# A change to a kernel

A Trainium2 kernel in Tile. Each change is traced through the code before it is run; then its result is given, and at the end why.

## The inputs

From the reference program:

~~~python
kernel_name = 'mk_conv_preact_d2_conv_nhwc128_39c7fb'
~~~

The reference program's inputs, by name, type and shape:

~~~text
x: float32 [4, 128, 128, 128]
L0_conv_off_w: float32 [2, 3, 3, 64, 18]
L0_conv_off_b: float32 [2, 18]
L0_conv_dw_w: float32 [2, 3, 3, 1, 576]
L0_conv_dw_b: float32 [2, 576]
L0_conv_pw_w: float32 [2, 1, 1, 576, 64]
L0_conv_pw_b: float32 [2, 64]
L1_conv_in_proj_w: float32 [2, 128, 512]
L1_conv_conv_w: float32 [2, 256, 1, 4]
L1_conv_conv_b: float32 [2, 256]
L1_conv_x_proj_w: float32 [2, 256, 40]
L1_conv_dt_proj_w: float32 [2, 8, 256]
L1_conv_dt_proj_b: float32 [2, 256]
L1_conv_A_log: float32 [2, 256, 16]
L1_conv_D_param: float32 [2, 256]
L1_conv_out_proj_w: float32 [2, 256, 128]
~~~

## The kernel

This version passes the check below. Lines that stand in the diff are not repeated here, as marked.

~~~python
# ... lines 1 to 4 stand in the diff
from concourse.masks import make_identity
from concourse._compat import with_exitstack
F32 = mybir.dt.float32
I32 = mybir.dt.int32
AF = mybir.ActivationFunctionType
ALU = mybir.AluOpType
PSUM = bass.MemoryType.PSUM
DRAM = bass.MemoryType.DRAM
P = 128
G = 2
CG = 64
NT = 9
RB = 8
SR = 4
TB = SR * P
NL = 2
NC = 2
NS = 16
NQ = 4
# ... lines 24 to 29 stand in the diff
    pm = ps.tile([P, 512], F32, tag="t", name=f"pm_{name}")
    nc.tensor.matmul(pm[:, 0:1], gavg, mv[:, 0:1], start=True, stop=True)
    gm = pool.tile([P, 1], F32, tag="gn_m", name=f"gm_{name}")
    nc.vector.tensor_copy(gm, pm[:, 0:1])
    d = pool.tile([P, 1], F32, tag="gn_d", name=f"gd_{name}")
    nc.vector.tensor_tensor(d, mv[:, 0:1], gm, ALU.subtract)
    q = pool.tile([P, 1], F32, tag="gn_q", name=f"gq_{name}")
    nc.vector.scalar_tensor_tensor(q, d, d, mv[:, 1:2], op0=ALU.mult, op1=ALU.add)
    pv = ps.tile([P, 512], F32, tag="t", name=f"pv_{name}")
    nc.tensor.matmul(pv[:, 0:1], gavg, q, start=True, stop=True)
    v = pool.tile([P, 1], F32, tag="gn_v", name=f"gv_{name}")
    nc.vector.tensor_scalar(v, pv[:, 0:1], eps, None, ALU.add)
    s = pool.tile([P, 1], F32, tag="gn_s", name=f"gs_{name}")
    nc.scalar.activation(s, v, AF.Sqrt)
    scale = pool.tile([P, 1], F32, tag=f"gn_scale_{name}", name=f"scale_{name}")
    nc.vector.reciprocal(scale, s)
    bias = pool.tile([P, 1], F32, tag=f"gn_bias_{name}", name=f"bias_{name}")
    nc.vector.scalar_tensor_tensor(bias, gm, -1.0, scale, op0=ALU.mult, op1=ALU.mult)
    return scale, bias
@with_exitstack
def block_kernel(ctx: ExitStack, tc: tile.TileContext, a: dict, out: bass.AP):
    nc = tc.nc
    x = a["x"]
    B, H, W, C = x.shape
    assert W == P and C == P and H % RB == 0
    NBLK = H // RB
    HP, WP = H + 2, W + 2
    const = ctx.enter_context(tc.tile_pool(name="const", bufs=1))
    dram = ctx.enter_context(tc.tile_pool(name="dram", bufs=1, space=DRAM))
    ident = const.tile([P, P], F32, name="ident")
    make_identity(nc, ident)
    def load(name, shape, src=None):
        t = const.tile(shape, F32, name=f"c_{name}")
        nc.sync.dma_start(t, a[name] if src is None else src)
        return t
    gavg = load("gavg", [P, P])
    x1 = [dram.tile([P, H * W], F32, name=f"x1_{b}") for b in range(B)]
    gn2 = []
# ... lines 68 to 273 stand in the diff
        pbc = l1.enter_context(tc.tile_pool(name="l1bc", bufs=3))
        pd = l1.enter_context(tc.tile_pool(name="l1d", bufs=3, space=DRAM))
        ps = l1.enter_context(tc.tile_pool(name="l1ps", bufs=4, space=PSUM))
        psy = l1.enter_context(tc.tile_pool(name="l1psy", bufs=2, space=PSUM))
        def loadw(name, shape):
            t = cw.tile(shape, F32, name=f"w_{name}")
            nc.sync.dma_start(t, a[name])
            return t
        inw = loadw("inw", [P, NL, 4 * P])
        cvw = loadw("cvw", [P, NL, NC, DCONV])
        cvb = loadw("cvb", [P, NL, NC])
        xpw = loadw("xpw", [P, NL, NC, XP])
        dtw = loadw("dtw", [DTR, NL, NC * P])
        dtb = loadw("dtb", [P, NL, NC])
        alog = loadw("alog", [P, NL, NC, NS])
        dpar = loadw("dpar", [P, NL, NC])
        ow = loadw("ow", [P, NL, NC, P])
        aneg = cw.tile([P, NL, NC, NS], F32, name="aneg")
        nc.scalar.activation(aneg, alog, AF.Exp)
        nc.vector.tensor_scalar(aneg, aneg, -1.0, None, ALU.mult)
        ddiag = cw.tile([P, NL, NC, P], F32, name="ddiag")
        for l in range(NL):
            for c in range(NC):
                nc.vector.tensor_scalar(ddiag[:, l, c, :], ident, dpar[:, l, c : c + 1], None, ALU.mult)
        NDA = 3
        das = [cw.tile([P, NQ, SR, P], F32, name=f"da{i}") for i in range(NDA)]
        for t in das:
            nc.vector.memset(t, 0.0)
        n_da = [0]
        NB = B * H // SR
        def pre(st, l):
            blk = st["blk"]
            nm = f"{blk}_{l}"
            if l == 0:
                b, off = divmod(blk * TB, H * W)
                st["x1t"] = p2.tile([P, TB], F32, tag="x1t", name=f"x1t_{nm}", bufs=4)
                nc.sync.dma_start(st["x1t"], x1[b][:, off : off + TB])
                h = p2.tile([P, TB], F32, tag="h0", name=f"h0_{nm}")
                scale, bias = gn2[b]
                nc.scalar.activation(h, st["x1t"], AF.Identity, scale=scale, bias=bias)
            else:
                h = st["h"]
            cv = p2.tile([P, NC, SR, P], F32, tag="cv", name=f"cv_{nm}", bufs=1)
            for c in range(NC):
                px = ps.tile([P, TB], F32, tag="t", name=f"pu_{nm}_{c}")
                nc.tensor.matmul(px, inw[:, l, c * P : (c + 1) * P], h, start=True, stop=True)
                raw = p2.tile([P, SR, DCONV - 1 + P], F32, tag="raw", name=f"raw_{nm}_{c}", bufs=4)
                nc.gpsimd.memset(raw[:, :, 0 : DCONV - 1], 0.0)
                nc.scalar.copy(raw[:, :, DCONV - 1 :], px.rearrange("p (s t) -> p s t", s=SR))
                for j in range(DCONV):
                    v = raw[:, :, j : j + P]
                    wj = cvw[:, l, c, j : j + 1]
                    if j == 0:
                        nc.vector.tensor_scalar(cv[:, c], v, wj, cvb[:, l, c : c + 1], ALU.mult, ALU.add)
                    else:
                        nc.vector.scalar_tensor_tensor(cv[:, c], v, wj, cv[:, c], op0=ALU.mult, op1=ALU.add)
            u = p2.tile([P, NC, TB], F32, tag="u", name=f"u_{nm}")
            nc.scalar.activation(u, cv.rearrange("p c s t -> p c (s t)"), AF.Silu)
            g = p2.tile([P, NC, TB], F32, tag="g", name=f"g_{nm}")
            for c in range(NC):
                px = ps.tile([P, TB], F32, tag="t", name=f"pr_{nm}_{c}")
                nc.tensor.matmul(px, inw[:, l, (NC + c) * P : (NC + c + 1) * P], h, start=True, stop=True)
                tc.keep_in_program_order(nc.scalar.activation(g[:, c], px, AF.Silu))
            pdb = ps.tile([P, TB], F32, tag="t", name=f"pdb_{nm}")
            for c in range(NC):
                nc.tensor.matmul(pdb[0:XP], xpw[:, l, c, :], u[:, c], start=(c == 0), stop=(c == NC - 1))
            dbl = p2.tile([XP, TB], F32, tag="dbl", name=f"dbl_{nm}")
            nc.scalar.copy(dbl, pdb[0:XP])
            bcd = pd.tile([2 * NS, TB], F32, tag="bcd", name=f"bcd_{nm}")
            nc.sync.dma_start(bcd, dbl[DTR:XP, :])
            e = p2.tile([P, NC, TB], F32, tag="e", name=f"e_{nm}")
            de = p2.tile([P, NC, TB], F32, tag="de", name=f"de_{nm}")
            for c in range(NC):
                pdt = ps.tile([P, TB], F32, tag="t", name=f"pdt_{nm}_{c}")
                nc.tensor.matmul(pdt, dtw[:, l, c * P : (c + 1) * P], dbl[0:DTR, :], start=True, stop=True)
                bias = dtb[:, l, c : c + 1]
                nc.scalar.activation(e[:, c], pdt, AF.Abs, bias=bias)
                nc.scalar.activation(de[:, c], pdt, AF.Relu, bias=bias)
            nc.scalar.activation(e, e, AF.Exp, scale=-1.0)
            ln = p2.tile([P, NC, TB], F32, tag="ln", name=f"ln_{nm}", bufs=1)
            nc.scalar.activation(ln, e, AF.Ln, bias=1.0)
            w1 = p2.tile([P, NC, TB], F32, tag="w1", name=f"w1_{nm}", bufs=1)
            nc.gpsimd.tensor_scalar(w1, e, 1.0, 1.0, ALU.add, ALU.subtract)
            nc.gpsimd.tensor_tensor(e, e, w1, ALU.subtract)
            nc.gpsimd.tensor_tensor(e, e, ln, ALU.add)
            nc.gpsimd.tensor_tensor(de, de, e, ALU.add)
            du = p2.tile([P, NC, TB], F32, tag="du", name=f"du_{nm}")
            nc.gpsimd.tensor_tensor(du, de, u, ALU.mult)
            st.update(u=u, g=g, delta=de, du=du, bcd=bcd)
        def main(st, l):
            blk = st["blk"]
            nm = f"{blk}_{l}"
            ys = []
            for c in range(NC):
                y = psy.tile([P, TB], F32, tag=f"y{c}", name=f"y_{nm}_{c}")
                nc.tensor.matmul(y, ddiag[:, l, c, :], st["u"][:, c], start=True, stop=False)
                ys.append(y)
            for q in range(NS // NQ):
                bc = []
                for w in range(2):
                    t = pbc.tile([P, NQ, TB], F32, tag=f"bc{w}", name=f"bc{w}_{nm}_{q}")
                    n0 = w * NS + q * NQ
                    nc.sync.dma_start(t, st["bcd"][n0 : n0 + NQ, :].partition_broadcast(P))
                    bc.append(t)
                for c in range(NC):
                    da = das[n_da[0] % NDA]
                    n_da[0] += 1
                    dv = st["delta"][:, c].rearrange("p (s t) -> p s t", s=SR)
                    for n in range(NQ):
                        s = q * NQ + n
                        nc.scalar.activation(
                            da[:, n, :, 1:], dv[:, :, 1:], AF.Exp, scale=aneg[:, l, c, s : s + 1]
                        )
                    hs = p2.tile([P, NQ, TB], F32, tag="hs", name=f"hs_{nm}_{q}_{c}", bufs=3)
                    nc.vector.tensor_tensor(
                        hs, st["du"][:, c].unsqueeze(1).to_broadcast([P, NQ, TB]), bc[0], ALU.mult
                    )
                    hf = hs.rearrange("p n t -> p (n t)")
                    nc.vector.tensor_tensor_scan(
                        hf, da.rearrange("p n s t -> p (n s t)"), hf, 0.0, ALU.mult, ALU.add
                    )
                    nc.vector.tensor_tensor(hs, hs, bc[1], ALU.mult)
                    for n in range(NQ):
                        nc.tensor.matmul(
                            ys[c], ident, hs[:, n, :], start=False, stop=(q == NS // NQ - 1 and n == NQ - 1)
                        )
            ygs = []
            for c in range(NC):
                yg = p2.tile([P, TB], F32, tag=f"yg{c}", name=f"yg_{nm}_{c}", bufs=1)
                nc.vector.tensor_tensor(yg, ys[c], st["g"][:, c], ALU.mult)
                ygs.append(yg)
            po = ps.tile([P, TB], F32, tag="t", name=f"pout_{nm}")
            if l < NL - 1:
                for c in range(NC):
                    nc.tensor.matmul(po, ow[:, l, c, :], ygs[c], start=(c == 0), stop=(c == NC - 1))
                h = p2.tile([P, TB], F32, tag="h1", name=f"h1_{nm}", bufs=3)
                nc.scalar.copy(h, po)
                st["h"] = h
            else:
                for i in range(SR):
                    o = po[:, i * P : (i + 1) * P]
                    nc.tensor.matmul(o, st["x1t"][:, i * P : (i + 1) * P], ident, start=True, stop=False)
                    for c in range(NC):
                        nc.tensor.matmul(
                            o, ygs[c][:, i * P : (i + 1) * P], ow[:, l, c, :], start=False, stop=(c == NC - 1)
                        )
                ot = p2.tile([P, SR, P], F32, tag="ot", name=f"ot_{nm}")
                nc.scalar.copy(ot.rearrange("p r c -> p (r c)"), po)
                b, row = divmod(blk * SR, H)
                nc.sync.dma_start(out[b, row : row + SR].rearrange("r w c -> w r c"), ot)
        jobs = []
        for i in range(0, NB, 2):
            sts = [{"blk": blk} for blk in range(i, min(i + 2, NB))]
            jobs += [(st, l) for l in range(NL) for st in sts]
        pre(*jobs[0])
        for i, job in enumerate(jobs):
            if i + 1 < len(jobs):
# ... lines 431 to 464 stand in the diff
    a["cvb"] = m["conv_b"].reshape(NL, NC, P).transpose(2, 0, 1)
    a["xpw"] = m["x_proj_w"].reshape(NL, NC, P, XP).transpose(2, 0, 1, 3)
    a["dtw"] = m["dt_proj_w"].transpose(1, 0, 2)
    a["dtb"] = m["dt_proj_b"].reshape(NL, NC, P).transpose(2, 0, 1)
    a["alog"] = m["A_log"].reshape(NL, NC, P, NS).transpose(2, 0, 1, 3)
    a["dpar"] = m["D_param"].reshape(NL, NC, P).transpose(2, 0, 1)
    a["ow"] = m["out_proj_w"].reshape(NL, NC, P, P).transpose(2, 0, 1, 3)
    a.update(_consts(a["x"].shape[1]))
    return {k: np.ascontiguousarray(v) for k, v in a.items()}
def build(arrays):
    import concourse.bacc as bacc
    nc = bacc.Bacc("TRN2", target_bir_lowering=False, num_devices=1)
    a = {
        k: nc.dram_tensor(f"in_{k}", v.shape, mybir.dt.from_np(v.dtype), kind="ExternalInput").ap()
        for k, v in arrays.items()
    }
    out = nc.dram_tensor("out_0", arrays["x"].shape, F32, kind="ExternalOutput").ap()
    with tile.TileContext(nc) as tc:
        block_kernel(tc, a, out)
    return nc
def kernel(**inputs):
    from concourse.bass_utils import run_bass_kernel_spmd as run
    arrays = _layout(inputs)
    nc = build(arrays)
    r = run(nc, [{f"in_{k}": v for k, v in arrays.items()}], core_ids=[0])
    return r.results[0]["out_0"]
~~~

## The check

Each version is built for the chip and then run in the instruction-level simulator with its race detector on. The run must end, and the outputs must be finite and agree with the reference within bounds. A version can fail by a data race, a semaphore race, a deadlock, NaN or inf, wrong values, a read of memory that it has not written, or a refusal by the build. The simulator fills memory that was never written with NaN and refuses most reads of bytes that still belong to an earlier tile. Tile gives a tile its slot at its first write; tiles of one tag take their slots in the order in which the code first writes them, while other ready work may be reordered; a deadlock over slots is found when the kernel is built. The race detector takes semaphore waits and drains, with what follows from them, as order. Queue order serves between TensorE's matmuls and transposes, except in the row-tile case below; on another engine it does not order a compute instruction's write after an earlier compute instruction's read, whatever the distance. It also counts as data races, when nothing orders them, two engines on one PSUM bank and 32-partition quadrant, reads included; two matmuls from different row tiles of one tiling mode into one bank and quadrant; and two Pool instructions in which different Q7 cores both read or both write the same 16 partitions, the cores being counted from each operand's start partition. A wait on an engine's compute instruction covers its earlier compute instructions. Most reads of SBUF or PSUM bytes last written under another tensor's name are refused, padding included.

## Change 1, to the kernel above

~~~diff
--- before.py
+++ after.py
@@ -1,4 +1,5 @@
 from contextlib import ExitStack
+import numpy as np
 import concourse.bass as bass
 import concourse.tile as tile
 from concourse import mybir
@@ -24,6 +25,8 @@
 DTR = 8
 DCONV = 4
 XP = DTR + 2 * NS
+SLOT_G = np.array([0] * 8 + [1] * 8 + [0, 1])
+SLOT_T = np.array(list(range(8)) * 2 + [8, 8])
 def group_norm(nc, pool, ps, stats, gavg, eps, name):
     mv = pool.tile([P, 2], F32, tag="gn_mv", name=f"mv_{name}")
     nc.vector.bn_aggr(mv, stats)
@@ -68,206 +71,303 @@
     with ExitStack() as l0:
         cw = l0.enter_context(tc.tile_pool(name="l0w", bufs=1))
         small = l0.enter_context(tc.tile_pool(name="l0small", bufs=1))
-        ps = l0.enter_context(tc.tile_pool(name="l0ps", bufs=4, space=PSUM))
-        psa = l0.enter_context(tc.tile_pool(name="l0psa", bufs=2, space=PSUM))
+        pb = l0.enter_context(tc.tile_pool(name="l0b", bufs=2))
+        ps = l0.enter_context(tc.tile_pool(name="l0ps", bufs=5, space=PSUM))
+        psa = l0.enter_context(tc.tile_pool(name="l0psa", bufs=3, space=PSUM))
         def loadw(name, shape, src=None):
             t = cw.tile(shape, F32, name=f"w_{name}")
             nc.sync.dma_start(t, a[name] if src is None else src)
             return t
-        offw = loadw("offw", [P, NT, 36])
-        offb = loadw("offb", [P, 36], a["offb"].partition_broadcast(P))
+        offw = loadw("offw", [P, NT, 64])
+        offb = loadw("offb", [P, 1])
         gx = loadw("gx", [P, 18])
-        gy = loadw("gy", [P, RB + 1, 18])
+        gy = loadw("gy", [P, 4, 18])
+        goff = loadw("goff", [P, 18], a["goff"].partition_broadcast(P))
         dw = loadw("dw", [P, NT, NT])
         dwb = loadw("dwb", [P, NT])
-        pw = loadw("pw", [P, NT, P])
+        pw = loadw("pw", [P, NT, CG])
         pwb = loadw("pwb", [P, 1])
-        xn = cw.tile([P, HP, WP], F32, name="xn")
+        ones = cw.tile([P, P], F32, name="ones")
+        nc.vector.memset(ones, 1.0)
+        wc = cw.tile([P, NT, NT, CG], F32, name="wc")
+        nc.vector.tensor_tensor(
+            wc,
+            dw.unsqueeze(3).to_broadcast([P, NT, NT, CG]),
+            pw.unsqueeze(2).to_broadcast([P, NT, NT, CG]),
+            ALU.mult,
+        )
+        def half(u, g):
+            return (slice(0, P), u + 4 * g) if u < 4 else (slice(CG * g, CG * g + CG), 8)
+        pcb = ps.tile([P, 512], F32, tag="t", name="pcb")
+        for g in range(G):
+            o = slice(CG * g, CG * g + CG)
+            for u in range(5):
+                sl, v = half(u, g)
+                nc.tensor.matmul(
+                    pcb[o, 0:1], pw[sl, v, :], dwb[sl, v : v + 1],
+                    start=(u == 0), stop=(u == 4), skip_group_check=True,
+                )
+        cbias = cw.tile([P, 1], F32, name="cbias")
+        nc.vector.tensor_tensor(cbias, pcb[:, 0:1], pwb, ALU.add)
+        xn = cw.tile([P, RB + 2, WP], F32, name="xn")
         nc.vector.memset(xn, 0.0)
-        NSB = 3
-        sbuf_s = [cw.tile([P, RB + 2, WP], F32, name=f"s{i}") for i in range(NSB)]
+        NSB = 6
+        sbuf_s = [cw.tile([P, 4, WP], F32, name=f"s{i}") for i in range(NSB)]
         for t in sbuf_s:
             nc.vector.memset(t, 0.0)
-        halo = cw.tile([P, NT, 2, P], F32, name="halo")
-        for b in range(B):
-            table = dram.tile([G, H - 1, W, 4 * CG], F32, name=f"table_{b}")
-            with tc.tile_pool(name=f"A{b}", bufs=3) as pa, tc.tile_pool(name=f"T{b}", bufs=2) as pt:
-                stats = pa.tile([P, H // 4, 6], F32, tag="stats", name=f"stats_{b}", bufs=1)
-                for j in range(H // 4):
-                    xr = pa.tile([P, 4, P], F32, tag="xr", name=f"xr_{b}_{j}")
-                    nc.sync.dma_start(xr, x[b, 4 * j : 4 * j + 4].rearrange("r w c -> w r c"))
-                    pt4 = ps.tile([P, 4, P], F32, tag="t", name=f"pt4_{b}_{j}")
-                    for i in range(4):
-                        nc.tensor.transpose(pt4[:, i, :], xr[:, i, :], ident)
-                    nc.vector.bn_stats(stats[:, j, :], pt4.rearrange("p r w -> p (r w)"))
-                    nc.scalar.copy(xn[:, 1 + 4 * j : 5 + 4 * j, 1 : W + 1], pt4)
-                scale, bias = group_norm(nc, small, ps, stats, gavg, 1e-5, f"a{b}")
-                for j in range(H // 8):
-                    v = xn[:, 1 + 8 * j : 9 + 8 * j, 1 : W + 1]
-                    nc.scalar.activation(v, v, AF.Identity, scale=scale, bias=bias)
-                stage = {}
-                def staged(y):
-                    k = y // 4
-                    if k not in stage:
-                        stage[k] = pt.tile([P, 4, G, 4, CG], F32, tag="stage", name=f"stage_{b}_{k}", bufs=3)
-                    return stage[k]
-                for j in range(H // 4):
-                    for sx in range(2):
-                        nat = ps.tile([P, 4, P], F32, tag="t", name=f"nat_{b}_{j}_{sx}")
-                        for i in range(4):
-                            nc.tensor.transpose(nat[:, i, :], xn[:, 1 + 4 * j + i, 1 + sx : 1 + sx + W], ident)
-                        nv = nat.rearrange("p r (g c) -> p r g c", g=G)
-                        cp = nc.scalar.copy if sx else nc.vector.tensor_copy
-                        cp(staged(4 * j)[:, :, :, sx, :], nv)
-                        if j:
-                            cp(staged(4 * j - 1)[:, 3, :, 2 + sx, :], nv[:, 0])
-                        cp(staged(4 * j)[:, 0:3, :, 2 + sx, :], nv[:, 1:4])
-                    done = [j - 1] if j else []
-                    if j == H // 4 - 1:
-                        done.append(j)
-                    for k in done:
-                        n = 4 if k < H // 4 - 1 else 3
+        n_s = [0]
+        NJ = H // 4
+        stats, norm, table = {}, {}, {}
+        def stats_part(b, j):
+            if j == 0:
+                stats[b] = small.tile([P, NJ, 6], F32, tag="stats", name=f"stats_{b}", bufs=2)
+            xr = pb.tile([P, 4, P], F32, tag="xr", name=f"xr_{b}_{j}", bufs=3)
+            nc.sync.dma_start(xr, x[b, 4 * j : 4 * j + 4].rearrange("r w c -> w r c"))
+            pt4 = ps.tile([P, 4, P], F32, tag="t", name=f"pt4_{b}_{j}")
+            for i in range(4):
+                nc.tensor.transpose(pt4[:, i, :], xr[:, i, :], ident)
+            nc.vector.bn_stats(stats[b][:, j, :], pt4.rearrange("p r w -> p (r w)"))
+        def norm_part(b):
+            scale, bias = group_norm(nc, small, ps, stats[b], gavg, 1e-5, f"a{b}")
+            rows = []
+            for nm, v in (("s", scale), ("b", bias)):
+                dg = small.tile([P, P], F32, tag="dg", name=f"dg_{nm}_{b}")
+                nc.vector.tensor_scalar(dg, ident, v, None, ALU.mult)
+                pr = ps.tile([P, 512], F32, tag="t", name=f"prow_{nm}_{b}")
+                nc.tensor.matmul(pr[:, 0:P], ones, dg, start=True, stop=True)
+                row = small.tile([P, P], F32, tag=f"row_{nm}", name=f"row_{nm}_{b}", bufs=2)
+                nc.scalar.copy(row, pr[:, 0:P])
+                rows.append(row)
+            norm[b] = (scale, bias, rows[0], rows[1])
+        def table_part(b, j):
+            if j == 0:
+                table[b] = dram.tile([G * (H - 1) * W, 2, 2 * CG], F32, name=f"table_{b}")
+            n = 4 if j < NJ - 1 else 3
+            _, _, srow, brow = norm[b]
+            xr = pb.tile([P, 5, P], F32, tag="xt", name=f"xt_{b}_{j}")
+            xv = xr[:, 0 : n + 1]
+            nc.sync.dma_start(xv, x[b, 4 * j : 4 * j + n + 1].rearrange("r w c -> w r c"))
+            nc.vector.tensor_tensor(xv, xv, srow.unsqueeze(1).to_broadcast([P, n + 1, P]), ALU.mult)
+            nr = pb.tile([P, 5, P], F32, tag="nr", name=f"nr_{b}_{j}")
+            nc.vector.tensor_tensor(
+                nr[:, 0 : n + 1], xv, brow.unsqueeze(1).to_broadcast([P, n + 1, P]), ALU.add
+            )
+            for g in range(G):
+                e0 = (g * (H - 1) + 4 * j) * W
+                for sx in range(2):
+                    parts = [(0, n, 0)] if e0 or not sx else [(0, 1, 1), (1, n - 1, 0)]
+                    for r, m, p0 in parts:
+                        e = e0 + r * W - sx
+                        tv = table[b][e + p0 : e + m * W, sx]
+                        if p0 == 0:
+                            tv = tv.rearrange("(r w) e -> w r e", w=W)
+                        else:
+                            tv = tv.unsqueeze(1)
+                        for sy in range(2):
+                            nc.sync.dma_start(
+                                tv[:, :, CG * sy : CG * sy + CG],
+                                nr[p0:, r + sy : r + sy + m, CG * g : CG * g + CG],
+                            )
+        locs = {}
+        def prep(b, k):
+            scale, bias = norm[b][0:2]
+            w0 = 2 if k else 1
+            w1 = RB + 2 if k < NBLK - 1 else RB + 1
+            if k:
+                nc.scalar.copy(xn[:, 0:2, :], xn[:, RB : RB + 2, :])
+            else:
+                nc.vector.memset(xn[:, 0, :], 0.0)
+            if k == NBLK - 1:
+                nc.vector.memset(xn[:, RB + 1, :], 0.0)
+            for w in range(w0, w1, 4):
+                n = min(4, w1 - w)
+                nm = f"{b}_{k}_{w}"
+                r = RB * k - 1 + w
+                xr = pb.tile([P, 4, P], F32, tag="xr", name=f"xw_{nm}", bufs=3)
+                nc.sync.dma_start(xr[:, 0:n], x[b, r : r + n].rearrange("r w c -> w r c"))
+                pw4 = ps.tile([P, 4, P], F32, tag="t", name=f"pw4_{nm}")
+                for i in range(n):
+                    nc.tensor.transpose(pw4[:, i, :], xr[:, i, :], ident)
+                nc.scalar.activation(xn[:, w : w + n, 1 : W + 1], pw4[:, 0:n], AF.Identity, scale=scale, bias=bias)
+            pof = ps.tile([P, 512], F32, tag="t", name=f"pof_{b}_{k}")
+            for t in range(NT):
+                ky, kx = divmod(t, 3)
+                for h in range(2):
+                    nc.tensor.matmul(
+                        pof[64 * h : 64 * h + 64, :].rearrange("p (r w) -> p r w", w=W),
+                        offw[:, t, :],
+                        xn[:, 4 * h + ky : 4 * h + ky + 4, kx : kx + W],
+                        start=(t == 0),
+                        stop=(t == NT - 1),
+                        skip_group_check=True,
+                    )
+            off = pb.tile([P, 4, P], F32, tag="off", name=f"off_{b}_{k}", bufs=1)
+            nc.scalar.activation(off.rearrange("p r w -> p (r w)"), pof, AF.Identity, bias=offb)
+            po = ps.tile([P, 4, 2, 64], F32, tag="t", name=f"po_{b}_{k}")
+            for i in range(4):
+                nc.tensor.transpose(po[:, i].rearrange("p h o -> p (h o)"), off[:, i, :], ident)
+            loc = pb.tile([P, RB, 36], F32, tag="loc", name=f"loc_{b}_{k}", bufs=1)
+            lx, ly = loc[:, :, 0:18], loc[:, :, 18:36]
+            for h in range(2):
+                r = slice(4 * h, 4 * h + 4)
+                nc.vector.tensor_tensor(
+                    lx[:, r], po[:, :, h, 0:18], gx.unsqueeze(1).to_broadcast([P, 4, 18]), ALU.add
+                )
+                nc.vector.scalar_tensor_tensor(
+                    ly[:, r], gy, float(RB * k + 4 * h), po[:, :, h, 18:36], op0=ALU.add, op1=ALU.add
+                )
+            axes = ((slice(0, 36), W),) if H == W else ((slice(0, 18), W), (slice(18, 36), H))
+            for ax, n in axes:
+                nc.vector.tensor_scalar(loc[:, :, ax], loc[:, :, ax], 0.0, float(n - 1), ALU.max, ALU.min)
+            fi = pb.tile([P, RB, 36], I32, tag="fi", name=f"fi_{b}_{k}", bufs=1)
+            nc.vector.tensor_copy(fi, loc)
+            fl = pb.tile([P, RB, 36], F32, tag="fl", name=f"fl_{b}_{k}", bufs=1)
+            nc.vector.tensor_copy(fl, fi)
+            up = pb.tile([P, RB, 36], F32, tag="up", name=f"up_{b}_{k}", bufs=1)
+            wn = pb.tile([P, RB, 2, 36], F32, tag="wn", name=f"wn_{b}_{k}", bufs=1)
+            for ax, n in axes:
+                f, u, l = fl[:, :, ax], up[:, :, ax], loc[:, :, ax]
+                nc.vector.scalar_tensor_tensor(u, f, float(n - 2), l, op0=ALU.min, op1=ALU.is_gt)
+                nc.vector.scalar_tensor_tensor(f, f, float(n - 2), u, op0=ALU.min, op1=ALU.subtract)
+                v0, v1 = wn[:, :, 0, ax], wn[:, :, 1, ax]
+                nc.vector.scalar_tensor_tensor(v0, f, 1.0, l, op0=ALU.add, op1=ALU.subtract)
+                nc.vector.tensor_tensor(v1, l, f, ALU.subtract)
+                nc.vector.scalar_tensor_tensor(v1, l, float(n - 1), v1, op0=ALU.is_lt, op1=ALU.mult)
+            wt = pb.tile([P, NT, RB, 4, 2], F32, tag="wt", name=f"wt_{b}_{k}")
+            for sx in range(2):
+                for sy in range(2):
+                    nc.vector.tensor_tensor(
+                        wt[:, :, :, 2 * sx + sy, :].rearrange("p u r v -> p r u v"),
+                        wn[:, :, sx, 0:18].rearrange("p r (u v) -> p r u v", v=2),
+                        wn[:, :, sy, 18:36].rearrange("p r (u v) -> p r u v", v=2),
+                        ALU.mult,
+                    )
+            fx, fy = fl[:, :, 0:18], fl[:, :, 18:36]
+            nc.vector.scalar_tensor_tensor(fx, fy, float(W), fx, op0=ALU.mult, op1=ALU.add)
+            idx = pb.tile([P, RB, 18], I32, tag="idx", name=f"idx_{b}_{k}")
+            nc.vector.tensor_tensor(idx, fx, goff.unsqueeze(1).to_broadcast([P, RB, 18]), ALU.add)
+            locs[b, k] = (wt, idx)
+        accs, xos, stats2 = {}, {}, {}
+        def start_sums(b, j):
+            acc = psa.tile([P, 4, P], F32, tag="acc", name=f"acc_{b}_{j}")
+            q0 = 1 if j == 0 else 0
+            q1 = 1 if j == NJ else 4
+            xr = pb.tile([P, 4, P], F32, tag="xr", name=f"xs_{b}_{j}", bufs=3)
+            r = 4 * j - 1
+            nc.sync.dma_start(xr[:, q0:q1], x[b, r + q0 : r + q1].rearrange("r w c -> w r c"))
+            for q in range(q0, q1):
+                nc.tensor.matmul(
+                    acc[:, q, :], xr[:, q, :], ident, start=(q == q0), stop=False, skip_group_check=True
+                )
+            accs[b, j] = acc
+        def end_sums(b, j):
+            acc = accs.pop((b, j))
+            for q0, q1 in ((0, 1), (1, 4)):
+                r = 4 * j - 1 + q0
+                if r < 0 or r >= H:
+                    continue
+                k = r // RB
+                if (b, k) not in xos:
+                    xos[b, k] = pb.tile([P, RB, P], F32, tag="xo", name=f"xo_{b}_{k}")
+                i = r % RB
+                nc.scalar.activation(
+                    xos[b, k][:, i : i + q1 - q0, :], acc[:, q0:q1, :], AF.Identity, bias=cbias
+                )
+                if i + q1 - q0 == RB:
+                    if k == 0:
+                        stats2[b] = small.tile([P, NJ, 6], F32, tag=f"stats2_{b}", name=f"stats2_{b}")
+                    xo = xos.pop((b, k)).rearrange("p r w -> p (r w)")
+                    for h in range(2):
+                        nc.vector.bn_stats(stats2[b][:, 2 * k + h, :], xo[:, 512 * h : 512 * h + 512])
+                    nc.sync.dma_start(x1[b][:, RB * P * k : RB * P * (k + 1)], xo)
+        def chunk(b, j):
+            wt, idx = locs[b, j // 2]
+            r0 = 4 * (j % 2)
+            flat = table[b][0 : G * (H - 1) * W - 1].rearrange("n s e -> n (s e)")
+            if j == 0:
+                start_sums(b, 0)
+            start_sums(b, j + 1)
+            for p in range(5):
+                units = [p, p + 4] if p < 4 else [8]
+                st = {}
+                for u in units:
+                    nm = f"{b}_{j}_{u}"
+                    gt = pb.tile([P, 2, 4, 4 * CG], F32, tag="gt", name=f"gt_{nm}", bufs=5)
+                    for r in range(4):
+                        for v in range(2):
+                            o = 2 * u + v
+                            nc.gpsimd.indirect_dma_start(
+                                out=gt[:, v, r],
+                                out_offset=None,
+                                in_=flat,
+                                in_offset=bass.IndirectOffsetOnAxis(ap=idx[:, r0 + r, o : o + 1], axis=0),
+                            )
+                    gw = pb.tile([P, 4, 4, 2, CG], F32, tag="gw", name=f"gw_{nm}")
+                    wv = wt[:, u, r0 : r0 + 4].rearrange("p r s v -> p (r s) v")
+                    nc.vector.tensor_tensor(
+                        gw.rearrange("p r s v c -> p (r s) v c"),
+                        gt.rearrange("p v r (s c) -> p (r s) v c", c=CG),
+                        wv.unsqueeze(3).to_broadcast([P, 16, 2, CG]),
+                        ALU.mult,
+                    )
+                    p4 = ps.tile([P, 4, P], F32, tag="t", name=f"p4_{nm}")
+                    for r in range(4):
+                        for s in range(4):
+                            nc.tensor.matmul(
+                                p4[:, r, :], gw[:, r, s].rearrange("p v c -> p (v c)"), ident,
+                                start=(s == 0), stop=(s == 3),
+                            )
+                    st[u] = sbuf_s[n_s[0] % NSB]
+                    n_s[0] += 1
+                    nc.scalar.copy(st[u][:, :, 1 : W + 1], p4)
+                for e in range(NT):
+                    ky, kx = divmod(e, 3)
+                    for i0, ra, rb in ((0, 0, 2 + ky), (1, 2 + ky, 4)):
+                        if j == 0 and i0 == 0 and ky == 2:
+                            ra = 1
+                        if j == NJ - 1 and i0 == 1:
+                            rb = min(rb, 3 + ky)
+                        ra, rb = max(ra, 0), min(rb, 4)
+                        if j == NJ - 1 and i0 == 1 and ky == 0:
+                            rb = 3
+                        if ra >= rb:
+                            continue
+                        q = ra + 2 - ky - 4 * i0
                         for g in range(G):
-                            nc.sync.dma_start(
-                                table[g, 4 * k : 4 * k + n].rearrange("r w e -> w r e"),
-                                stage[k][:, 0:n, g].rearrange("p r s c -> p r (s c)"),
-                            )
-            flat = table.rearrange("g h w e -> (g h w) e")
-            with ExitStack() as lb:
-                pb = lb.enter_context(tc.tile_pool(name=f"B{b}", bufs=2))
-                pg = lb.enter_context(tc.tile_pool(name=f"G{b}", bufs=2))
-                stats2 = small.tile([P, H // 4, 6], F32, tag=f"stats2_{b}", name=f"stats2_{b}")
-                nc.vector.memset(halo, 0.0)
-                for k in range(NBLK):
-                    y0 = RB * k + 1 if k else 0
-                    y1 = min(RB * k + RB + 1, H)
-                    R = y1 - y0
-                    s0 = 2 if k else 1
-                    po = ps.tile([P, 512], F32, tag="t", name=f"po_{b}_{k}")
-                    pov = po[:, 0 : R * 36].rearrange("p (r o) -> p r o", o=36)
-                    for r in range(R):
-                        for t in range(NT):
-                            ky, kx = divmod(t, 3)
+                            sl, v = half(p, g)
                             nc.tensor.matmul(
-                                pov[:, r, :],
-                                xn[:, y0 + r + ky, kx : kx + W],
-                                offw[:, t, :],
-                                start=(t == 0),
-                                stop=(t == NT - 1),
-                            )
-                    loc = pb.tile([P, R, 36], F32, tag="loc", name=f"loc_{b}_{k}")
-                    nc.vector.tensor_tensor(loc, pov, offb.unsqueeze(1).to_broadcast([P, R, 36]), ALU.add)
-                    lx, ly = loc[:, :, 0:18], loc[:, :, 18:36]
-                    nc.vector.tensor_tensor(lx, lx, gx.unsqueeze(1).to_broadcast([P, R, 18]), ALU.add)
-                    nc.vector.scalar_tensor_tensor(ly, gy[:, 0:R, :], float(y0), ly, op0=ALU.add, op1=ALU.add)
-                    nc.vector.tensor_scalar(lx, lx, 0.0, float(W - 1), ALU.max, ALU.min)
-                    nc.vector.tensor_scalar(ly, ly, 0.0, float(H - 1), ALU.max, ALU.min)
-                    fi = pb.tile([P, R, 36], I32, tag="fi", name=f"fi_{b}_{k}")
-                    nc.vector.tensor_copy(fi, loc)
-                    fl = pb.tile([P, R, 36], F32, tag="fl", name=f"fl_{b}_{k}")
-                    nc.vector.tensor_copy(fl, fi)
-                    up = pb.tile([P, R, 36], F32, tag="up", name=f"up_{b}_{k}")
-                    wn = pb.tile([P, R, 2, 36], F32, tag="wn", name=f"wn_{b}_{k}")
-                    for ax, n in ((slice(0, 18), W), (slice(18, 36), H)):
-                        f, u, l = fl[:, :, ax], up[:, :, ax], loc[:, :, ax]
-                        nc.vector.scalar_tensor_tensor(u, f, float(n - 2), l, op0=ALU.min, op1=ALU.is_gt)
-                        nc.vector.scalar_tensor_tensor(f, f, float(n - 2), u, op0=ALU.min, op1=ALU.subtract)
-                        w0, w1 = wn[:, :, 0, ax], wn[:, :, 1, ax]
-                        nc.vector.scalar_tensor_tensor(w0, f, 1.0, l, op0=ALU.add, op1=ALU.subtract)
-                        nc.vector.tensor_tensor(w1, l, f, ALU.subtract)
-                        nc.vector.scalar_tensor_tensor(w1, l, float(n - 1), w1, op0=ALU.is_lt, op1=ALU.mult)
-                    wt = pb.tile([P, NT, R, 4, G], F32, tag="wt", name=f"wt_{b}_{k}")
-                    for sy in range(2):
-                        for sx in range(2):
-                            nc.vector.tensor_tensor(
-                                wt[:, :, :, 2 * sy + sx, :].rearrange("p t r g -> p r t g"),
-                                wn[:, :, sx, 0:18].rearrange("p r (t g) -> p r t g", g=G),
-                                wn[:, :, sy, 18:36].rearrange("p r (t g) -> p r t g", g=G),
-                                ALU.mult,
-                            )
-                    fx, fy = fl[:, :, 0:18], fl[:, :, 18:36]
-                    nc.vector.scalar_tensor_tensor(fx, fy, float(W), fx, op0=ALU.mult, op1=ALU.add)
-                    idx = pb.tile([P, R, NT, G], I32, tag="idx", name=f"idx_{b}_{k}")
-                    fxg = fx.rearrange("p r (t g) -> p r t g", g=G)
-                    for g in range(G):
-                        nc.vector.tensor_scalar(idx[:, :, :, g], fxg[:, :, :, g], float(g * (H - 1) * W), None, ALU.add)
-                    acc = psa.tile([P, RB, P], F32, tag="acc", name=f"acc_{b}_{k}")
-                    xr = pb.tile([P, RB, P], F32, tag="xres", name=f"xres_{b}_{k}")
-                    nc.sync.dma_start(xr, x[b, RB * k : RB * k + RB].rearrange("r w c -> w r c"))
-                    accs = [acc[:, 4 * h : 4 * h + 4, :] for h in range(RB // 4)]
-                    for h in range(RB // 4):
-                        for i in range(4):
-                            nc.tensor.matmul(
-                                acc[:, 4 * h + i, :], xr[:, 4 * h + i, :], ident,
-                                start=(i == 0), stop=False, skip_group_check=True,
-                            )
-                    for t in range(NT):
-                        st = sbuf_s[(k * NT + t) % NSB]
-                        if k:
-                            nc.scalar.copy(st[:, 0:2, 1 : W + 1], halo[:, t])
-                        else:
-                            nc.gpsimd.memset(st[:, 0, 1 : W + 1], 0.0)
-                        for r0 in range(0, R, 4):
-                            n = min(4, R - r0)
-                            nm = f"{b}_{k}_{t}_{r0}"
-                            gt = pg.tile([P, G, n, 4 * CG], F32, tag="gt", name=f"gt_{nm}", bufs=4)
-                            for r in range(n):
-                                for g in range(G):
-                                    nc.gpsimd.indirect_dma_start(
-                                        out=gt[:, g, r, :],
-                                        out_offset=None,
-                                        in_=flat,
-                                        in_offset=bass.IndirectOffsetOnAxis(
-                                            ap=idx[:, r0 + r, t, g : g + 1], axis=0
-                                        ),
-                                    )
-                            gw = pg.tile([P, n, 4, G, CG], F32, tag="gw", name=f"gw_{nm}", bufs=2)
-                            wv = wt[:, t, r0 : r0 + n].rearrange("p r s g -> p (r s) g")
-                            nc.vector.tensor_tensor(
-                                gw.rearrange("p r s g c -> p (r s) g c"),
-                                gt.rearrange("p g r (s c) -> p (r s) g c", c=CG),
-                                wv.unsqueeze(3).to_broadcast([P, 4 * n, G, CG]),
-                                ALU.mult,
-                            )
-                            p4 = ps.tile([P, 4, P], F32, tag="t", name=f"p4_{nm}")
-                            for i in range(n):
-                                for s in range(4):
-                                    nc.tensor.matmul(
-                                        p4[:, i, :],
-                                        gw[:, i, s].rearrange("p g c -> p (g c)"),
-                                        ident,
-                                        start=(s == 0),
-                                        stop=(s == 3),
-                                    )
-                            nc.scalar.copy(st[:, s0 + r0 : s0 + r0 + n, 1 : W + 1], p4[:, 0:n, :])
-                        if k == NBLK - 1:
-                            nc.gpsimd.memset(st[:, RB + 1, 1 : W + 1], 0.0)
-                        else:
-                            nc.scalar.copy(halo[:, t], st[:, RB : RB + 2, 1 : W + 1])
-                        d = pb.tile([P, RB, P], F32, tag="d", name=f"d_{b}_{k}_{t}", bufs=3)
-                        for e in range(NT):
-                            ky, kx = divmod(e, 3)
-                            v = st[:, ky : ky + RB, kx : kx + W]
-                            we = dw[:, t, e : e + 1]
-                            if e == 0:
-                                nc.vector.tensor_scalar(d, v, we, dwb[:, t : t + 1], ALU.mult, ALU.add)
-                            else:
-                                nc.vector.scalar_tensor_tensor(d, v, we, d, op0=ALU.mult, op1=ALU.add)
-                        for h in range(RB // 4):
-                            nc.tensor.matmul(
-                                accs[h].rearrange("p r w -> p (r w)"),
-                                pw[:, t, :],
-                                d[:, 4 * h : 4 * h + 4, :].rearrange("p r w -> p (r w)"),
+                                accs[b, j + i0][CG * g : CG * g + CG, q : q + rb - ra, :],
+                                wc[sl, v, e, :],
+                                st[p + 4 * g if p < 4 else 8][sl, ra:rb, kx : kx + W],
                                 start=False,
-                                stop=(t == NT - 1),
+                                stop=(p == 4),
                                 skip_group_check=True,
                             )
-                    xo = pb.tile([P, RB * P], F32, tag="xo", name=f"xo_{b}_{k}")
-                    nc.scalar.activation(xo, acc.rearrange("p r w -> p (r w)"), AF.Identity, bias=pwb)
-                    for h in range(RB // 4):
-                        nc.vector.bn_stats(stats2[:, 2 * k + h, :], xo[:, 512 * h : 512 * h + 512])
-                    nc.sync.dma_start(x1[b][:, RB * P * k : RB * P * (k + 1)], xo)
-            gn2.append(group_norm(nc, const, ps, stats2, gavg, 1e-5, f"b{b}"))
+            end_sums(b, j)
+            if j == NJ - 1:
+                end_sums(b, NJ)
+        for j in range(NJ):
+            stats_part(0, j)
+        norm_part(0)
+        for j in range(NJ):
+            table_part(0, j)
+        prep(0, 0)
+        for b in range(B):
+            todo = []
+            if b + 1 < B:
+                todo += [lambda j=j: stats_part(b + 1, j) for j in range(NJ)]
+                todo += [lambda: norm_part(b + 1)]
+                todo += [lambda j=j: table_part(b + 1, j) for j in range(NJ)]
+            per = -(-len(todo) // max(NJ - 2, 1))
+            for j in range(NJ):
+                chunk(b, j)
+                for f in todo[per * j : per * (j + 1)]:
+                    f()
+                if j % 2 == 0 and j // 2 + 1 < NBLK:
+                    prep(b, j // 2 + 1)
+                if j == NJ - 2 and b + 1 < B:
+                    prep(b + 1, 0)
+            gn2.append(group_norm(nc, const, ps, stats2[b], gavg, 1e-5, f"b{b}"))
     with ExitStack() as l1:
         cw = l1.enter_context(tc.tile_pool(name="l1w", bufs=1))
         p2 = l1.enter_context(tc.tile_pool(name="l1p2", bufs=2))
@@ -431,34 +531,33 @@
                 pre(*jobs[i + 1])
             main(*job)
 def _consts(H):
-    import numpy as np
     c = {}
     c["gavg"] = np.kron(np.eye(32), np.full((4, 4), 0.25)).astype(np.float32)
-    taps = np.arange(NT).repeat(G)
-    c["gx"] = (np.arange(P)[:, None] + (taps % 3 - 1)[None, :]).astype(np.float32)
-    gy = np.arange(RB + 1)[:, None] + (taps // 3 - 1)[None, :]
-    c["gy"] = np.ascontiguousarray(np.broadcast_to(gy[None], (P, RB + 1, 18))).astype(np.float32)
+    c["gx"] = (np.arange(P)[:, None] + (SLOT_T % 3 - 1)[None, :]).astype(np.float32)
+    gy = np.arange(4)[:, None] + (SLOT_T // 3 - 1)[None, :]
+    c["gy"] = np.ascontiguousarray(np.broadcast_to(gy[None], (P, 4, 18))).astype(np.float32)
+    c["goff"] = (SLOT_G * (H - 1) * P).astype(np.float32)
     return c
 def _layout(inputs):
-    import numpy as np
     i = {k: np.asarray(v) for k, v in inputs.items()}
     f = np.float32
     a = {"x": i["x"]}
     w = i["L0_conv_off_w"].reshape(G, NT, CG, NT, 2)
-    offw = np.zeros((G, CG, NT, 2, NT, G), f)
-    offb = np.zeros((2, NT, G), f)
-    pw = np.zeros((G, CG, NT, G, CG), f)
+    offw = np.zeros((G, CG, NT, 64), f)
+    offb = np.zeros((2, 64), f)
+    for s, (g, t) in enumerate(zip(SLOT_G, SLOT_T)):
+        for ax in range(2):
+            offw[g, :, :, 18 * ax + s] = w[g, :, :, t, ax].T
+            offb[:, 18 * ax + s] = i["L0_conv_off_b"][g].reshape(NT, 2)[t, ax]
+    a["offw"] = offw.reshape(P, NT, 64)
+    a["offb"] = offb.reshape(P, 1)
     pws = i["L0_conv_pw_w"].reshape(G, NT, CG, CG)
-    for g in range(G):
-        offw[g, :, :, :, :, g] = w[g].transpose(1, 0, 3, 2)
-        offb[:, :, g] = i["L0_conv_off_b"][g].reshape(NT, 2).T
-        pw[g, :, :, g, :] = pws[g].transpose(1, 0, 2)
-    a["offw"] = offw.reshape(P, NT, 36)
-    a["offb"] = offb.reshape(36)
-    a["pw"] = pw.reshape(P, NT, P)
+    dws = i["L0_conv_dw_w"].reshape(G, NT, NT, CG)
+    dwbs = i["L0_conv_dw_b"].reshape(G, NT, CG)
+    a["pw"] = pws[SLOT_G, SLOT_T].reshape(NT, P, CG).transpose(1, 0, 2)
+    a["dw"] = dws[SLOT_G, :, SLOT_T].transpose(0, 2, 1).reshape(NT, P, NT).transpose(1, 0, 2)
+    a["dwb"] = dwbs[SLOT_G, SLOT_T].reshape(NT, P).T
     a["pwb"] = i["L0_conv_pw_b"].reshape(P, 1)
-    a["dw"] = i["L0_conv_dw_w"].reshape(G, NT, NT, CG).transpose(0, 3, 2, 1).reshape(P, NT, NT)
-    a["dwb"] = i["L0_conv_dw_b"].reshape(G, NT, CG).transpose(0, 2, 1).reshape(P, NT)
     m = {k[len("L1_conv_") :]: v for k, v in i.items() if k.startswith("L1_conv_")}
     a["inw"] = m["in_proj_w"].transpose(1, 0, 2)
     a["cvw"] = m["conv_w"].reshape(NL, NC, P, DCONV).transpose(2, 0, 1, 3)
~~~

### Trace

1. The hunks, in order.
- Module import of numpy. `SLOT_G`, `SLOT_T`: 18 slots (group, tap).
- Level 0 pools: `pb` new; `ps` 5 banks, `psa` 3 banks; `offw` 64 wide, `offb` [P,1], `gy` 4 rows, `goff`, `pw` [P,9,64].
- `wc` = dw×pw, `pcb`/`cbias`, `xn` cut to 10 rows, six `sbuf_s` of 4 rows.
- `stats_part`, `norm_part`, `table_part`: table entries now (sx, sy, c), written from natural-layout rows.
- `prep`: window of `xn`, offset convolution by column halves, `loc`, `wt`, `idx`.
- `start_sums`, `end_sums`, `chunk`: gather, transpose, fused 3x3 and pointwise matmuls into `acc`.
- Driver loop; then `_consts` and `_layout`.

2. Space. PSUM: `acc` is [P,4,128] F32 = 2048 B, one bank; 5+3 = 8 banks, exactly the eight. SBUF: `gt` 5×8192, `gw` 2×8192, `wc` 20736, `sbuf_s` 12480, `xo` 8192, the rest well under 60 KB: about 150 KB of 208.

3. Layout. Unit u holds slots 2u and 2u+1: units 0-3 are group 0 taps 0-7, units 4-7 group 1, unit 8 tap 8 of both. `half(u, g)` gives unit u+4g on 128 partitions, or unit 8 on partitions 64g. `pws[SLOT_G, SLOT_T]` is [18,cin,cout]; reshaped to (9,128,64), the partition is v*64+cin. `dws[SLOT_G, :, SLOT_T]` has advanced indices split by a slice, so the slot dim goes first: [18, e, c]. Then `transpose(0, 2, 1)` gives [18,c,e]. The old `transpose(0, 3, 2, 1)` had dim 2 as t and dim 1 as e, which agrees. `dwbs` follows. `w[g, :, :, t, ax].T` is [c,ktap], as the old transpose placed it; column 18*ax+s keeps x in 0:18.

4. Table, first trip b=0, j=0, g=0. For sx=0: entries 0..4W-1, partition w to entry rW+w. For sx=1, e0=0: parts (0,1,1) and (1,3,0). The first slice is [0:127] from `nr[1:, ...]`, shape [127,1,64] on both sides. The second starts at entry W-1=127, so w=0 of row 1 goes to (row 0, x=127), a place no index names as x base ≤126. For j=1 e starts at 4W-1, following on. Last j: n=3, three rows, H-1 in all. Group 1 starts at (H-1)W-1, the last entry of group 0, unwritten until then. Is any entry left unwritten? Only N-1 with sx=1, and `flat` takes `0 : G*(H-1)*W - 1`. The largest index is (2H-3)W+126 = N-2, the last row of flat. Closed.

5. Values in the table: `row` = ones.T @ diag(scale), a broadcast of scale along the free dim, where channels lie in natural layout. x*scale+bias agrees with the ACT form to rounding. Weight position `2 * sx + sy` matches the flattened row (s e), e=sy*64+c.

6. `prep` rows. xn row i is image row 8k-1+i. k=0: w=1,5,9 with n=4,4,1, image rows 0..8; row 0 zeroed. k=1: rows 0:2 copied from 8:10 (images 7, 8), then w=2,6 give images 9..16. Last k: w=2,6 with n=4,3, to image H-1; row 9 zeroed. Columns 0 and 129 stay zero from the memset. The copy's source and target are disjoint; the later ACT write of rows 8-9 after the copy's read is a tracked WAR on the tile.

7. Offset convolution: M=64 into partitions 64h of one bank, with two open groups. Does the start of h=1 clear h=0's bits? Per the Trainium skill's PSUM page, the clear covers bank × quadrants written; h=0 is quadrants 0-1, h=1 quadrants 2-3. Closed by `pof[64 * h : 64 * h + 64, :]`. Transposing `off` gives `po[:, i, h, o]`, 512 floats; `loc` row 4h+i takes it. Each DVE instruction there has one PSUM input. `gy` + 8k+4h is right. Columns 36-63 come from zero weights, finite. `goff` adds (H-1)*128 to group 1 slots, exact in fp32.

8. Accumulation windows. acc j row q is output row 4j-1+q. s row 4j+ra with tap ky goes to output 4j+ra+1-ky, so q=ra+2-ky, minus 4 for the next window: the printed formula.
- ky=0: i0=0 rows 0-1 to q 2-3; i0=1 rows 2-3 to q 0-1.
- ky=1: rows 0-2 to q 1-3; row 3 to q 0.
- ky=2: rows 0-3 to q 0-3; none next.
- j=0, ky=2: ra=1, skipping output -1.
- j=NJ-1: ky=0 rb=3, q 0 only; ky=1 row 3 to q 0.
So each write lands on a q that `start_sums` wrote (q0=1 for j=0, q1=1 for j=NJ).

9. Flags. `start=(q == q0)` on all 128 partitions clears the bank once; the other q overwrite on clear bits; everything later has start=False. acc j+1 gets stop at p=4 of chunk j and is continued in chunk j+1; the skill says last_mm behaves as 0x0, and `skip_group_check=True` is given. Closed.

10. Row tiles. p=4 has K=64: g=0 reads partitions 0-63 and writes 0-63; g=1 reads 64-127 and writes 64-127. Do two row tiles of one mode meet in a bank and quadrant? In quadrants 0-1 only row tile 0, in 2-3 only row tile 64. The other matmuls there are K=128, another tiling mode. `pcb` has the same pairing, since `o` and `sl` share g. The TensorE page states that MATMULs start and complete in program order; the row tile exception needs one mode. This is the most delicate access, and it closes on `slice(CG * g, CG * g + CG)` in both operands.

11. Slots. acc live: j and j+1; chunk 2 starts acc 3, whose slot is acc 0's, read out by `end_sums(b, 0)` earlier. `xr`, bufs 3, is freed by transposes or matmuls that need only an earlier-released PSUM slot. `wt`/`idx` with two slots: prep(b,2) follows chunk 2, while block 0 was last used in chunk 1. `sbuf_s`: six, at most two live per p, rewritten after tracked reads. No cycle.

12. `end_sums`. j=0: rows 0-2; j=1: row 3, rows 4-6; j=2: row 7 finishes k=0, then rows 8-10 open k=1. j=NJ: row H-1 finishes the last. All eight rows are written before `bn_stats` and the store. cbias = sum pw·dwb + pwb replaces the per-tap bias, constant over pixels, equal to the old sum.

13. Driver. todo has 2NJ+1 items, per=ceil((2NJ+1)/(NJ-2)), so all run by j=NJ-3 (or j=0 when NJ=2); `prep(b + 1, 0)` at NJ-2 finds norm. Lambdas bind j, and b is used inside its own trip. prep(b, last) precedes it at NJ-4, and its matmuls have their `xn` reads tracked. `stats2[b]` exists before the final group_norm.

14. Operand shapes: `gt` to (r s) merges as the r stride 256 = 4*64; three free dims. Gather output [P,256] matches a flat row. `st` moving views are two free dims, N ≤512.

15. Nothing found on the page fails. The riskiest access is the unit 8 matmul pair into the shared `acc` bank, closed by the equal g in row and column slices; after it, the wrapped sx=1 writes, closed by the N-1 slice. The forecast is a pass, with leftover risk in how the builder treats 64-row tiles mixed with full ones.

Verdict before the run: it passes the check (chance of passing: 83 in 100).

### Result

The version passed the check. It also gave the right result on a Trainium2 chip.

## Why change 1 passed

A near version was refused by the build:

~~~text
AssertionError: matmul: the stationary operand (lhsT) lowers to [[2048, 128], [256, 2], [1, 64]], which must be a [K, M] pattern with exactly one free dimension (got 3 dims including the partition dim); slice or rearrange lhsT so its free dims merge (the compiler back end: "RHS AP can only have one free dimension")
  line 571, in kernel: nc = build(arrays)
  line 566, in build: block_kernel(tc, a, out)
  line 347, in block_kernel: chunk(b, j)
  line 303, in chunk: nc.tensor.matmul(p4[:, r, :], gt[:, r, :, s, :], ident, start=(s == 0), stop=(s == 3))
~~~

From that version to this one (the hunks that bear on the fault; 3 others are left out):

~~~diff
--- before.py
+++ after.py
@@ -227,12 +234,13 @@
                 nc.vector.tensor_tensor(v1, l, f, ALU.subtract)
                 nc.vector.scalar_tensor_tensor(v1, l, float(n - 1), v1, op0=ALU.is_lt, op1=ALU.mult)
-            wt = pb.tile([P, RB, 18, 2, 2], F32, tag="wt", name=f"wt_{b}_{k}")
+            wt = pb.tile([P, NT, RB, 4, 2], F32, tag="wt", name=f"wt_{b}_{k}")
             for sx in range(2):
-                nc.vector.tensor_tensor(
-                    wt[:, :, :, sx, :],
-                    wn[:, :, sx, 0:18].unsqueeze(3).to_broadcast([P, RB, 18, 2]),
-                    wn[:, :, :, 18:36].rearrange("p r s o -> p r o s"),
-                    ALU.mult,
-                )
+                for sy in range(2):
+                    nc.vector.tensor_tensor(
+                        wt[:, :, :, 2 * sx + sy, :].rearrange("p u r v -> p r u v"),
+                        wn[:, :, sx, 0:18].rearrange("p r (u v) -> p r u v", v=2),
+                        wn[:, :, sy, 18:36].rearrange("p r (u v) -> p r u v", v=2),
+                        ALU.mult,
+                    )
             fx, fy = fl[:, :, 0:18], fl[:, :, 18:36]
             nc.vector.scalar_tensor_tensor(fx, fy, float(W), fx, op0=ALU.mult, op1=ALU.add)
@@ -285,21 +293,29 @@
                 for u in units:
                     nm = f"{b}_{j}_{u}"
-                    gt = pb.tile([P, 4, 2, 4, CG], F32, tag="gt", name=f"gt_{nm}", bufs=5)
+                    gt = pb.tile([P, 2, 4, 4 * CG], F32, tag="gt", name=f"gt_{nm}", bufs=5)
                     for r in range(4):
                         for v in range(2):
                             o = 2 * u + v
                             nc.gpsimd.indirect_dma_start(
-                                out=gt[:, r, v].rearrange("p s c -> p (s c)"),
+                                out=gt[:, v, r],
                                 out_offset=None,
                                 in_=flat,
                                 in_offset=bass.IndirectOffsetOnAxis(ap=idx[:, r0 + r, o : o + 1], axis=0),
                             )
-                    wv = wt[:, r0 : r0 + 4, 2 * u : 2 * u + 2].rearrange("p r v x y -> p r (v x y)")
-                    gv = gt.rearrange("p r v s c -> p r (v s) c")
-                    nc.vector.tensor_tensor(gv, gv, wv.unsqueeze(3).to_broadcast([P, 4, 8, CG]), ALU.mult)
+                    gw = pb.tile([P, 4, 4, 2, CG], F32, tag="gw", name=f"gw_{nm}")
+                    wv = wt[:, u, r0 : r0 + 4].rearrange("p r s v -> p (r s) v")
+                    nc.vector.tensor_tensor(
+                        gw.rearrange("p r s v c -> p (r s) v c"),
+                        gt.rearrange("p v r (s c) -> p (r s) v c", c=CG),
+                        wv.unsqueeze(3).to_broadcast([P, 16, 2, CG]),
+                        ALU.mult,
+                    )
                     p4 = ps.tile([P, 4, P], F32, tag="t", name=f"p4_{nm}")
                     for r in range(4):
                         for s in range(4):
-                            nc.tensor.matmul(p4[:, r, :], gt[:, r, :, s, :], ident, start=(s == 0), stop=(s == 3))
+                            nc.tensor.matmul(
+                                p4[:, r, :], gw[:, r, s].rearrange("p v c -> p (v c)"), ident,
+                                start=(s == 0), stop=(s == 3),
+                            )
                     st[u] = sbuf_s[n_s[0] % NSB]
                     n_s[0] += 1
~~~

The place that could most easily have broken is the stationary operand of the unit transposes. The message states the rule: lhsT must be a [K, M] pattern with exactly one free dimension.

The near version passed `gt[:, r, :, s, :]` from a tile `[P, 4, 2, 4, CG]`. There v steps 4*64 = 256 elements while c covers only 64, so the pattern stays `[[2048, 128], [256, 2], [1, 64]]` and cannot merge.

This version puts v next to c in `gw = pb.tile([P, 4, 4, 2, CG], ...)`. For a fixed r and s, v steps 64, exactly the run of c, so `gw[:, r, s].rearrange("p v c -> p (v c)")` is one dimension of 128 elements.

The regrouping adds no instruction in `chunk`, because the one weight multiply reads `gt` as `(r s) v c` and writes `gw`. It does take the extra tile `gw`, and `prep` now builds `wt` with four multiplies where the near version used two. Its three patterns are legal by the code's own strides:
- `gt` as `[P, 2, 4, 4 * CG]` merges r and s, since 256 = 4*64.
- `wt` as `[P, NT, RB, 4, 2]` merges r (step 8) with s (step 2, count 4).
- `gw` merges r (step 512) with s (step 128, count 4).

The other new stationary operands are already one run each: 64 elements for `wc[sl, v, e, :]`, `pw[sl, v, :]` and `offw[:, t, :]`, and 128 for `ones`, `xr[:, q, :]` and, in the transposes, `xr[:, i, :]` and `off[:, i, :]`.

The trace in hindsight. The pass forecast rests mainly on steps 8 to 10: accumulator windows, flags and row tiles. The operand rule that stopped the near version was not reached. Step 14 checks the merge of `gt` and the moving views ("two free dims, N ≤512") but does not test the stationary `gw[:, r, s]`, where 64 = CG lets v and c merge. Step 15 ranks the unit 8 pair as riskiest; that access is sound, yet no run shown broke there. The result settles the doubt left in step 15 about 64-row tiles mixed with full ones: the build, simulator and chip all accepted them here.

To carry over. When a change feeds a multi-dimensional tile slice to a matmul as lhsT, compute the element steps and confirm that its free dimensions merge into one; if they do not, see whether an earlier elementwise write can lay them out adjacent.
